# A change to a kernel

A Trainium2 kernel in Tile. Each change is traced through the code before it is run; then its result is given, and at the end why.

## The inputs

From the reference program:

~~~python
kernel_name = 'mk_conv_preact_d2_conv_nhwc64_970ad4'
~~~

The reference program's inputs, by name, type and shape:

~~~text
x: float32 [1, 512, 512, 64]
L0_conv_src_mask: int32 [1, 512]
L0_conv_norm_scale: float32 [64]
L0_conv_norm_bias: float32 [64]
L0_conv_Wl: float32 [64, 128]
L0_conv_bl: float32 [128]
L0_conv_Wr: float32 [64, 128]
L0_conv_br: float32 [128]
L0_conv_Wlg: float32 [64, 128]
L0_conv_blg: float32 [128]
L0_conv_Wrg: float32 [64, 128]
L0_conv_brg: float32 [128]
L0_conv_Wog: float32 [64, 128]
L0_conv_bog: float32 [128]
L0_conv_out_norm_scale: float32 [128]
L0_conv_out_norm_bias: float32 [128]
L0_conv_Wo: float32 [128, 64]
L0_conv_bo: float32 [64]
L1_conv_src_mask: int32 [1, 512]
L1_conv_norm_scale: float32 [64]
L1_conv_norm_bias: float32 [64]
L1_conv_Wl: float32 [64, 128]
L1_conv_bl: float32 [128]
L1_conv_Wr: float32 [64, 128]
L1_conv_br: float32 [128]
L1_conv_Wlg: float32 [64, 128]
L1_conv_blg: float32 [128]
L1_conv_Wrg: float32 [64, 128]
L1_conv_brg: float32 [128]
L1_conv_Wog: float32 [64, 128]
L1_conv_bog: float32 [128]
L1_conv_out_norm_scale: float32 [128]
L1_conv_out_norm_bias: float32 [128]
L1_conv_Wo: float32 [128, 64]
L1_conv_bo: float32 [64]
~~~

## The kernel

This version passes the check below.

~~~python
from contextlib import ExitStack
import concourse.bass as bass
import concourse.tile as tile
from concourse import mybir
from concourse._compat import with_exitstack
from concourse.masks import make_identity
F32 = mybir.dt.float32
I32 = mybir.dt.int32
AF = mybir.ActivationFunctionType
ALU = mybir.AluOpType
AX = mybir.AxisListType
PSUM = bass.MemoryType.PSUM
DRAM = bass.MemoryType.DRAM
P = 128
WIN = 4
NEAR = 2 * WIN + 1
S = 64
JC = 128
JW = 32
JU = 8
JQ = 4
NU = JC // JU
HB = 8
HA = 32
NB = 32
GN_EPS = 1e-5
LN_EPS = 1e-6
_NAMES = [
    "src_mask", "norm_scale", "norm_bias", "Wl", "bl", "Wr", "br", "Wlg", "blg", "Wrg", "brg",
    "Wog", "bog", "out_norm_scale", "out_norm_bias", "Wo", "bo",
]
def col(v: bass.AP) -> bass.AP:
    return v.rearrange("(p o) -> p o", o=1)
def row(v: bass.AP) -> bass.AP:
    return v.rearrange("(o n) -> o n", o=1)
def mid(v: bass.AP, n: int) -> bass.AP:
    p, c = v.shape
    return v.unsqueeze(1).broadcast_to([p, n, c])
def last(v: bass.AP, n: int) -> bass.AP:
    p, c = v.shape
    return v.unsqueeze(2).broadcast_to([p, c, n])
class Block:
    def __init__(self, s: int, lo: int, hi: int):
        self.s, self.lo, self.hi, self.m = s, lo, hi, hi - lo
def row_blocks(n: int) -> list:
    step = S - 2 * WIN
    starts = list(range(0, n - S, step)) + [n - S]
    blocks, done = [], 0
    for s in starts:
        hi = S if s + S == n else S - WIN
        blocks.append(Block(s, done - s, hi))
        done = s + hi
    return blocks
@with_exitstack
def tile_two_banded_layers(
    ctx: ExitStack,
    tc: tile.TileContext,
    x: bass.AP,
    layers: list,
    out: bass.AP,
):
    nc = tc.nc
    _, L, _, D = x.shape
    H = layers[0]["Wl"].shape[1]
    x, out = x[0], out[0]
    G = D // 2
    blocks = row_blocks(L)
    LH = L // 2
    const = ctx.enter_context(tc.tile_pool(name="const", bufs=1))
    sm = ctx.enter_context(tc.tile_pool(name="sm", bufs=2))
    dram = ctx.enter_context(tc.tile_pool(name="dram", bufs=1, space=DRAM))
    ps2 = ctx.enter_context(tc.tile_pool(name="ps2", bufs=2, space=PSUM))
    first = ctx.enter_context(ExitStack())
    ps = first.enter_context(tc.tile_pool(name="ps", bufs=3, space=PSUM))
    psa = first.enter_context(tc.tile_pool(name="psa", bufs=1, space=PSUM))
    mid_x = dram.tile([L, L, D], F32, name="mid_x")
    slab = S * (S + 2) * HA
    size = H // HA * slab
    left_of = dram.tile([len(blocks), size], F32, name="left_of")
    ident = const.tile([P, P], F32, name="ident")
    make_identity(nc, ident)
    all_ones = const.tile([P, P], F32, name="all_ones")
    nc.vector.memset(all_ones, 1.0)
    ones_row = const.tile([1, P], F32, name="ones_row")
    nc.vector.memset(ones_row, 1.0)
    same = const.tile([P, D], F32, name="same")
    nc.vector.tensor_tensor(same, ident[:, :D], ident[:, D:], ALU.add)
    pair = const.tile([P, G], F32, name="pair")
    nc.vector.tensor_reduce(pair, same.rearrange("p (g t) -> p g t", t=2), AX.X, ALU.add)
    nc.vector.tensor_scalar(
        same.rearrange("p (g t) -> p g t", t=2), last(pair, 2), 1.0 / (2.0 * L * L), None, ALU.mult
    )
    def one_bank():
        return ps.tile([P, 512], F32, tag="ps", name="bank")
    def two_banks():
        return ps2.tile([P, 1024], F32, tag="ps2", name="banks")
    def rsqrt(o: bass.AP, v: bass.AP):
        p, n = v.shape
        t = sm.tile([P, 3 * NB], F32, tag="rsqrt", name="rsqrt", bufs=1)[:p, :n]
        nc.vector.tensor_scalar(
            o.bitcast(I32), v.bitcast(I32), -0.5, float(0x5F3759DF), ALU.mult, ALU.add
        )
        nc.vector.tensor_tensor(t, o, o, ALU.mult)
        nc.vector.tensor_tensor(t, t, v, ALU.mult)
        nc.vector.scalar_tensor_tensor(t, t, -10.0 / 3.0, t, ALU.add, ALU.mult)
        nc.vector.scalar_tensor_tensor(o, t, 5.0, o, ALU.add, ALU.mult)
        nc.vector.tensor_tensor(t, o, o, ALU.mult)
        nc.vector.scalar_tensor_tensor(t, t, -27.0 / 1024.0, v, ALU.mult, ALU.mult)
        nc.vector.scalar_tensor_tensor(o, t, 0.5625, o, ALU.add, ALU.mult)
    PARTS = (
        ("right", 2 * H), ("left", 2 * H), ("gate", H), ("Wo", D), ("ob", 1), ("add", 2 * D),
        ("m", LH), ("m2", LH), ("near", NEAR * JQ),
    )
    n_pack = sum(n for _, n in PARTS)
    def views(pack: bass.AP) -> dict:
        r, at = {}, 0
        for nm, n in PARTS:
            r[nm] = pack[:, at : at + n]
            at += n
        r["near"] = r["near"].rearrange("p (d r) -> p d r", r=JQ)
        return r
    def rectangles(i0: int, i1: int):
        while i0 < i1:
            q, r = divmod(i0, JQ)
            if r or i1 - i0 < JQ:
                n = min(JQ - r, i1 - i0)
                yield q, q + 1, r, r + n
                i0 += n
            else:
                n = (i1 - i0) // JQ
                yield q, q + n, 0, JQ
                i0 += n * JQ
    def near_rows(d: int):
        return max(0, -d), L - max(0, d)
    def strided(v: bass.AP, at: int, q: int, r: int, step: int, n: int) -> bass.AP:
        return bass.AP(
            tensor=v.tensor, offset=v.offset + at, ap=[[JQ * step, q], [step, r], [1, n]]
        )
    def fetch_layer(i: int, w: dict, tmp) -> dict:
        def new(nm: str, shape: list, dt=F32):
            f[nm] = tmp.tile(shape, dt, name=f"{nm}_{i}")
            return f[nm]
        f = {}
        load = nc.scalar.dma_start
        new("raw", [P, 5 * H])
        new("ns", [P, 1])
        new("nb", [P, 1])
        for e in range(2):
            part = slice(e * D, (e + 1) * D)
            for n, nm in enumerate(("r", "rg", "l", "lg", "og")):
                load(f["raw"][part, n * H : (n + 1) * H], w[f"W{nm}"])
            load(f["ns"][part], col(w["norm_scale"]))
            load(f["nb"][part], col(w["norm_bias"]))
        new("brow", [1, 5 * H])
        for n, nm in enumerate(("r", "rg", "l", "lg", "og")):
            load(f["brow"][:, n * H : (n + 1) * H], row(w[f"b{nm}"]))
        load(new("osc", [H, 1]), col(w["out_norm_scale"]))
        load(new("obr", [H, 1]), col(w["out_norm_bias"]))
        load(new("wo", [H, D]), w["Wo"])
        load(new("bo", [1, D]), row(w["bo"]))
        load(new("mi", [1, L], I32), w["src_mask"])
        load(new("mq", [P, JQ], I32), w["src_mask"][0].rearrange("(q r) -> q r", r=JQ))
        nc.gpsimd.memset(new("ci", [P, NEAR, JQ], I32), 0)
        for k in range(NEAR):
            d = k - WIN
            for q0, q1, r0, r1 in rectangles(*near_rows(d)):
                at = JQ * q0 + r0 + d
                load(
                    f["ci"][q0:q1, k, r0:r1],
                    strided(w["src_mask"], at, q1 - q0, r1 - r0, 1, 1).rearrange(
                        "q r o -> q (r o)"
                    ),
                )
        return f
    def solve_layer(i: int, f: dict, r: dict, tmp, half: bass.AP):
        raw, brow = f["raw"], f["brow"]
        nc.vector.tensor_scalar(brow, brow, 1.0 / D, None, ALU.mult)
        hb = tmp.tile([P, P], F32, tag="hb", name=f"hb{i}")
        nc.vector.tensor_scalar(hb, half, f["nb"], None, ALU.mult)
        aug = tmp.tile([P, 5 * H], F32, tag="aug", name=f"aug{i}")
        nc.vector.tensor_scalar(aug, raw, f["ns"], None, ALU.mult)
        for nm, lo, hi in (("right", 0, 2), ("left", 2, 4), ("gate", 4, 5)):
            lo, hi = lo * H, hi * H
            pm = one_bank()[:, : hi - lo]
            nc.tensor.matmul(pm, lhsT=half, rhs=aug[:, lo:hi], start=True, stop=True)
            pb = one_bank()[:, : hi - lo]
            nc.tensor.matmul(pb, lhsT=hb, rhs=raw[:, lo:hi], start=True, stop=False)
            nc.tensor.matmul(pb, lhsT=ones_row, rhs=brow[:, lo:hi], start=False, stop=True)
            nc.vector.tensor_tensor(r[nm], aug[:, lo:hi], pm, ALU.subtract)
            nc.vector.tensor_tensor(r[nm], r[nm], pb, ALU.add)
        osc = f["osc"]
        tiny = tmp.tile([H, 1], F32, tag="tiny", name=f"tiny{i}")
        nc.vector.tensor_tensor(tiny, osc, osc, ALU.mult)
        nc.vector.tensor_scalar(tiny, tiny, 1e-37, None, ALU.is_lt)
        keep_os = tmp.tile([H, 1], F32, tag="keep_os", name=f"keep_os{i}")
        nc.vector.tensor_scalar(keep_os, tiny, -1.0, 1.0, ALU.mult, ALU.add)
        nc.vector.tensor_tensor(osc, osc, keep_os, ALU.mult)
        nc.vector.tensor_scalar(tiny, tiny, 1e-18, None, ALU.mult)
        nc.vector.tensor_tensor(osc, osc, tiny, ALU.add)
        inv = tmp.tile([H, 1], F32, tag="inv", name=f"inv{i}")
        nc.vector.reciprocal(inv, osc)
        nc.vector.tensor_tensor(r["ob"], f["obr"], inv, ALU.mult)
        nc.vector.tensor_scalar(r["Wo"], f["wo"], osc, None, ALU.mult)
        pb = one_bank()
        nc.tensor.matmul(pb[:, :D], lhsT=ones_row, rhs=f["bo"], start=True, stop=True)
        add = r["add"].rearrange("p (t c) -> p t c", c=D)
        nc.vector.tensor_copy(add[:, 0, :], pb[:, :D])
        if i == 0:
            bias = tmp.tile([P, G], F32, name="bias")
            nc.vector.tensor_reduce(
                bias, add[:, 0, :].rearrange("p (g t) -> p g t", t=2), AX.X, ALU.add
            )
            nc.vector.scalar_tensor_tensor(bias, bias, 0.5, total, ALU.mult, ALU.add)
            spread(shift, bias)
        op = ALU.add if i else ALU.subtract
        nc.vector.tensor_tensor(add[:, 0, :], add[:, 0, :], shift, op)
        nc.vector.tensor_copy(add[:, 1, :], add[:, 0, :])
        mf = tmp.tile([1, L], F32, tag="mf", name=f"mf{i}")
        nc.vector.tensor_copy(mf, f["mi"])
        pm = one_bank()
        nc.tensor.matmul(pm[:, :L], lhsT=ones_row, rhs=mf, start=True, stop=True)
        for e in range(2):
            part = slice(e * S, (e + 1) * S)
            for o in range(2):
                nc.vector.tensor_copy(
                    r["m"][part].rearrange("p (n o k) -> p o n k", o=2, k=2)[:, o],
                    pm[part, e * LH : (e + 1) * LH].rearrange(
                        "p (n k o) -> p o n k", o=2, k=2
                    )[:, o],
                )
        nc.vector.tensor_tensor(r["m2"], r["m"], r["m"], ALU.mult)
        near = r["near"]
        nc.vector.tensor_copy(near, f["ci"])
        nc.vector.tensor_tensor(near, near, near, ALU.mult)
        mq = tmp.tile([P, JQ], F32, tag="mqf", name=f"mqf{i}")
        nc.vector.tensor_copy(mq, f["mq"])
        nc.vector.tensor_tensor(near, near, mid(mq, NEAR), ALU.mult)
    def spread(o: bass.AP, v: bass.AP):
        nc.vector.tensor_copy(o.rearrange("p (g t) -> p g t", t=2), last(v, 2))
    ga = const.tile([P, D], F32, name="ga")
    gb = const.tile([P, D], F32, name="gb")
    shift = const.tile([P, D], F32, name="shift")
    total = const.tile([P, G], F32, name="total")
    def group_affine(mean: bass.AP, var: bass.AP, pool):
        ve = pool.tile([P, D], F32, name="g_ve")
        nc.vector.tensor_scalar(ve, var, GN_EPS, None, ALU.add)
        rsqrt(ga, ve)
        nc.vector.scalar_tensor_tensor(gb, mean, -1.0, ga, ALU.mult, ALU.mult)
    def input_stats():
        flat = x.rearrange("h w c -> (h w) c").rearrange("(p n) c -> p n c", p=P)
        per = L * L // P
        nt = min(128, per)
        n_t = per // nt
        with tc.tile_pool(name="gnx", bufs=3) as gx, tc.tile_pool(name="gns", bufs=1) as gs:
            st = gs.tile([P, G, n_t, 6], F32, name="gn_st")
            for t in range(n_t):
                xt = gx.tile([P, nt, D], F32, name="gn_x")
                nc.sync.dma_start(xt, flat[:, t * nt : (t + 1) * nt, :])
                for g in range(G):
                    nc.vector.bn_stats(st[:, g, t, :], xt[:, :, 2 * g : 2 * g + 2])
            mv = gs.tile([P, G, 2], F32, name="gn_mv")
            for g in range(G):
                nc.vector.bn_aggr(mv[:, g, :], st[:, g, :, :].rearrange("p t s -> p (t s)"))
            pm = one_bank()
            mean = gs.tile([P, G], F32, name="gn_mean")
            nc.vector.tensor_copy(mean, mv[:, :, 0])
            nc.tensor.matmul(pm[:, :G], lhsT=all_ones, rhs=mean, start=True, stop=True)
            tot = total
            nc.vector.tensor_scalar(tot, pm[:, :G], 1.0 / P, None, ALU.mult)
            dev = gs.tile([P, G], F32, name="gn_dev")
            nc.vector.tensor_tensor(dev, mean, tot, ALU.subtract)
            nc.vector.tensor_tensor(dev, dev, dev, ALU.mult)
            nc.vector.tensor_tensor(dev, dev, mv[:, :, 1], ALU.add)
            pv = one_bank()
            nc.tensor.matmul(pv[:, :G], lhsT=all_ones, rhs=dev, start=True, stop=True)
            var = gs.tile([P, G], F32, name="gn_var")
            nc.vector.tensor_scalar(var, pv[:, :G], 1.0 / P, None, ALU.mult)
            mc = gs.tile([P, D], F32, name="gn_mc")
            vc = gs.tile([P, D], F32, name="gn_vc")
            spread(mc, tot)
            spread(vc, var)
            group_affine(mc, vc, gs)
    pack = const.tile([P, n_pack], F32, name="pack")
    spare = dram.tile([P, n_pack], F32, name="spare")
    w = views(pack)
    with tc.tile_pool(name="setup", bufs=1) as tmp:
        half = tmp.tile([P, P], F32, name="half")
        nc.vector.memset(half, 0.0)
        for e in range(2):
            nc.vector.memset(half[e * D : (e + 1) * D, e * D : (e + 1) * D], 1.0 / D)
        nothing = tmp.tile([P, S * (S + 2) // 2], F32, name="nothing")
        nc.gpsimd.memset(nothing, 0.0)
        got = [fetch_layer(i, v, tmp) for i, v in enumerate(layers)]
        input_stats()
        z = left_of.rearrange("b (p n) -> (b p) n", n=S * (S + 2) // 2)
        for n in range(0, z.shape[0], P):
            nc.sync.dma_start(z[n : n + P], nothing[: min(P, z.shape[0] - n)])
        solve_layer(0, got[0], w, tmp, half)
        later_pack = tmp.tile([P, n_pack], F32, name="later_pack")
        solve_layer(1, got[1], views(later_pack), tmp, half)
        nc.sync.dma_start(spare, later_pack)
    class InOrder:
        def __init__(self, engine):
            self.engine = engine
        def __getattr__(self, name: str):
            f = getattr(self.engine, name)
            return lambda *a, **k: tc.keep_in_program_order(f(*a, **k))
    class en:
        tensor, vector, scalar, gpsimd, sync = map(
            InOrder, (nc.tensor, nc.vector, nc.scalar, nc.gpsimd, nc.sync)
        )
    keep = ctx.enter_context(tc.tile_pool(name="keep", bufs=1))
    RO = keep.tile([P, H // 2, 2 * JC - JW, 2], F32, name="RO")
    XR = [keep.tile([P, JU // 2, 2 * D + 1], F32, name=f"XR{i}") for i in range(3)]
    for t in XR:
        nc.vector.memset(t, 1.0)
    acc = psa.tile([P, 512], F32, name="acc")[:, : 2 * D + 1]
    later = dram.tile([len(blocks) * LH // JU, P, JU // 2, P], F32, name="later")
    zp = ctx.enter_context(tc.tile_pool(name="zp", bufs=12))
    ztp = ctx.enter_context(tc.tile_pool(name="ztp", bufs=3))
    ztg = ctx.enter_context(tc.tile_pool(name="ztg", bufs=2))
    lp = ctx.enter_context(tc.tile_pool(name="lp", bufs=2))
    wk = ctx.enter_context(tc.tile_pool(name="wk", bufs=3))
    onp = ctx.enter_context(tc.tile_pool(name="onp", bufs=1))
    gp = ctx.enter_context(tc.tile_pool(name="gp", bufs=3))
    class Unit:
        def __init__(self, at: int, blk: Block = None, j: int = 0, near: tuple = None):
            self.at, self.blk, self.j, self.near = at, blk, j, near
    def load(src: bass.AP, u: Unit):
        u.z = zp.tile([P, JU, D], F32, tag="z", name="z")
        if u.near is None:
            rows = slice(u.blk.s, u.blk.s + S)
            for e, j in enumerate((u.j, LH + u.j)):
                en.sync.dma_start(u.z[e * S : (e + 1) * S], src[rows, j : j + JU, :])
            return
        for n, k in enumerate(u.near):
            z, d = u.z[:, n * JQ : (n + 1) * JQ, :], k - WIN
            i0, i1 = near_rows(d)
            for q0, q1, r0, r1 in rectangles(i0, i1):
                at = ((JQ * q0 + r0) * (L + 1) + d * L) * D
                en.sync.dma_start(
                    z[q0:q1, r0:r1, :], strided(src, at, q1 - q0, r1 - r0, (L + 1) * D, D)
                )
            for q0, q1, r0, r1 in (*rectangles(0, i0), *rectangles(i1, L)):
                en.sync.dma_start(z[q0:q1, r0:r1, :], src[0:1, : r1 - r0, :])
    def affine(u: Unit):
        en.gpsimd.tensor_tensor(u.z, u.z, mid(ga, JU), ALU.mult)
        en.gpsimd.tensor_tensor(u.z, u.z, mid(gb, JU), ALU.add)
    def inner_stats(u: Unit, st: bass.AP, k: int):
        en.vector.bn_stats(st[:, k, :], u.z[:, 2 * k : 2 * k + 2, :].rearrange("p t c -> p c t"))
    def inner_norm(u: Unit):
        z = u.z.rearrange("p (k t) c -> p k t c", t=2)
        m = u.mean.unsqueeze(3).broadcast_to([P, JU // 2, 2, D])
        en.gpsimd.tensor_tensor(z, z, m, ALU.subtract)
        en.gpsimd.tensor_tensor(u.z, u.z, last(u.rs, D), ALU.mult)
    def transposed(u: Unit):
        u.t = ztp.tile([P, JU // 2, P], F32, tag="zT", name="zT")
        pt = one_bank()
        for k in range(JU // 2):
            en.tensor.transpose(
                pt[:, k * P : (k + 1) * P],
                u.z[:, 2 * k : 2 * k + 2, :].rearrange("p j c -> p (j c)"), ident,
            )
        en.scalar.activation(u.t.rearrange("c k p -> c (k p)"), pt, AF.Identity, bias=1.0)
        if u.near is None:
            en.sync.dma_start(later[u.at], u.t)
    def place(k: int, e: int) -> int:
        return k // 2 * 4 + 2 * e + k % 2
    def projected(u: Unit, q: int, w: bass.AP):
        pr = two_banks().rearrange("p (e k h) -> p e k h", e=2, k=JQ // 2)
        for k in range(JQ // 2):
            for e in range(2):
                part = slice(e * D, (e + 1) * D)
                en.tensor.matmul(
                    pr[:, e, k, :], lhsT=u.t[part, q // 2 + k, :], rhs=w[part],
                    start=True, stop=True,
                )
        return pr
    def right(u: Unit, q: int, w: dict):
        pr = projected(u, q, w["right"]).rearrange("p e k h -> p (e k) h")
        sg = wk.tile([P, JQ, H], F32, tag="sg", name="sg")
        en.scalar.activation(sg, pr[:, :, H:], AF.Sigmoid)
        en.vector.tensor_tensor(
            u.R[:, :, q : q + JQ, :],
            pr[:, :, :H].rearrange("p j (h t) -> p h j t", t=2),
            sg.rearrange("p j (h t) -> p h j t", t=2), ALU.mult,
        )
    def left(u: Unit, n: int, w: dict):
        k, q = u.near[n], n * JQ
        pr = projected(u, q, w["left"])
        sg = wk.tile([P, JQ, H], F32, tag="sg", name="sg")
        sv = sg.rearrange("p (k e) h -> p e k h", e=2)
        en.scalar.activation(sv, pr[:, :, :, H:], AF.Sigmoid)
        en.gpsimd.tensor_tensor(sg, sg, last(w["near"][:, k, :], H), ALU.mult)
        en.vector.tensor_tensor(sv, pr[:, :, :, :H], sv, ALU.mult)
        d = k - WIN
        i0, i1 = near_rows(d)
        for n, b in enumerate(blocks):
            for q0, q1, r0, r1 in rectangles(max(i0, b.s + b.lo), min(i1, b.s + b.hi)):
                i = JQ * q0 + r0 - b.s
                at = n * size + ((i + d) * S + i) * HA
                en.sync.dma_start(
                    bass.AP(
                        tensor=left_of.tensor, offset=left_of.offset + at,
                        ap=[
                            [JQ * (S + 1) * HA, q1 - q0], [(S + 1) * HA, r1 - r0],
                            [slab, H // HA], [1, HA],
                        ],
                    ),
                    sg[q0:q1, r0:r1, :].rearrange("q r (h x) -> q r h x", x=HA),
                )
    def take_left(n: int, h: int) -> bass.AP:
        A = lp.tile([P, S, HA], F32, tag="A", name="A")
        at = h * slab
        for e in range(2):
            en.sync.dma_start(
                A[e * S : (e + 1) * S].rearrange("p i h -> p (i h)"),
                left_of[n, at : at + S * S * HA].rearrange("(p x) -> p x", p=S),
            )
        return A
    def mix(c: int, A: bass.AP, h0: int, on_scalar: list):
        j0 = c % 2 * (JC - JW)
        R = RO[:, :, j0 : j0 + JC, :]
        pb = two_banks()
        ph = pb.rearrange("i (h j) -> i h j", j=JC)
        for turn in range(2):
            for h in range(HB // 2):
                for e in range(2):
                    part = slice(e * S, (e + 1) * S)
                    hh = (turn ^ e) * (HB // 2) + h
                    en.tensor.matmul(
                        ph[part, hh, :], lhsT=A[part, :, h0 % HA + hh],
                        rhs=R[part, (h0 + hh) // 2, :, hh % 2],
                        start=True, stop=True,
                    )
        q = HB // 4
        for n in range(2):
            o = R[:, h0 // 2 + n * q : h0 // 2 + (n + 1) * q]
            v = pb.rearrange("i (h t j) -> i h j t", t=2, j=JC)[:, n * q : (n + 1) * q]
            if on_scalar[n]:
                en.scalar.copy(o, v)
            else:
                en.vector.tensor_copy(o, v)
    class Out:
        def __init__(self, blk: Block, u: Unit):
            self.blk, self.at, self.j, self.RO = blk, u.at, u.j, u.R
    def out_stats(o: Out, st: bass.AP, k: int):
        en.vector.bn_stats(
            st[:, k, :], o.RO[:, :, 2 * k : 2 * k + 2, :].rearrange("p h j t -> p h t j")
        )
    def solve(w: dict, ins: list, outs: list, sti, sto):
        ni, no = len(ins) * JU, len(outs) * JU
        v = sm.tile([P, 3 * NB], F32, tag="var", name="var", bufs=1)[:, : ni + no]
        r = sm.tile([P, 3 * NB], F32, tag="rs", name="rs", bufs=3)[:, : ni + no]
        if ni:
            en.vector.tensor_scalar(
                v[:, :ni].rearrange("p (k t) -> p k t", t=2), sti[:, : ni // 2, 2::3],
                1.0 / D, LN_EPS, ALU.mult, ALU.add,
            )
            for n, u in enumerate(ins):
                u.rs = r[:, n * JU : (n + 1) * JU]
        if no:
            js = slice(outs[0].j, outs[0].j + no)
            vo = v[:, ni:]
            en.vector.scalar_tensor_tensor(
                vo.rearrange("p (k t) -> p k t", t=2), sto[:, :, 2::3], 1.0 / H,
                w["m2"][:, js].rearrange("p (k t) -> p k t", t=2), ALU.mult, ALU.mult,
            )
            en.vector.tensor_scalar(vo, vo, LN_EPS, None, ALU.add)
        rsqrt(r, v)
        if no:
            ro = r[:, ni:]
            nm = sm.tile([P, NB], F32, tag="nm", name="nm")
            en.vector.tensor_tensor(ro, ro, w["m"][:, js], ALU.mult)
            en.vector.scalar_tensor_tensor(
                nm.rearrange("p (k t) -> p k t", t=2), sto[:, :, 1::3], -1.0,
                ro.rearrange("p (k t) -> p k t", t=2), ALU.mult, ALU.mult,
            )
            for n, o in enumerate(outs):
                o.rs, o.nm = ro[:, n * JU : (n + 1) * JU], nm[:, n * JU : (n + 1) * JU]
    def norm(o: Out):
        o.on = onp.tile([P, JU, H], F32, tag="on", name="on")
        for j in range(JU):
            en.scalar.activation(
                o.on[:, j, :].rearrange("p (h t) -> p h t", t=2), o.RO[:, :, j, :],
                AF.Identity, bias=o.nm[:, j : j + 1], scale=o.rs[:, j : j + 1],
            )
    def recall(o: Out):
        o.t = ztg.tile([P, JU // 2, P], F32, tag="zg", name="zg")
        en.sync.dma_start(o.t, later[o.at])
    def gates(o: Out, w: dict):
        b = o.blk
        o.g = []
        pgs = [
            one_bank()[:, : 2 * JQ * b.m].rearrange("h (k p) -> h k p", p=b.m) for e in range(2)
        ]
        for e, pg in enumerate(pgs):
            part = slice(e * D, (e + 1) * D)
            en.tensor.matmul(
                pg, lhsT=w["gate"][part],
                rhs=o.t[part].rearrange("c k (e p) -> c (k e) p", e=2)[:, :, b.lo : b.hi],
                start=True, stop=True,
            )
        for pg in pgs:
            g = gp.tile([H, 2 * JQ * (S - WIN)], F32, tag="gate", name="gate")
            g = g[:, : 2 * JQ * b.m].rearrange("h (k p) -> h k p", p=b.m)
            en.scalar.activation(g, pg, AF.Sigmoid)
            o.g.append(g)
    def turned(o: Out, w: dict):
        b = o.blk
        o.zh = []
        for e in range(2):
            pt = one_bank()
            for k in range(JQ):
                en.tensor.transpose(
                    pt[:, k * P : (k + 1) * P], o.on[:, place(k, e), :], ident
                )
            zh = wk.tile([H, 2 * JQ * (S - WIN)], F32, tag="zh", name="zh")
            zh = zh[:, : 2 * JQ * b.m].rearrange("h (k p) -> h k p", p=b.m)
            en.vector.scalar_tensor_tensor(
                zh, pt.rearrange("h (k p) -> h k p", p=S)[:, :, b.lo : b.hi], w["ob"], o.g[e],
                ALU.add, ALU.mult,
            )
            o.zh.append(zh)
    def rows_of(v: bass.AP, o: Out, e: int):
        b, j = o.blk, e * LH + o.j
        return v[b.s + b.lo : b.s + b.hi, j : j + JU, :].rearrange("p (k t) c -> p k (t c)", t=2)
    def fetch(src: bass.AP, o: Out, w: dict, n: int):
        o.xr = XR[n % len(XR)]
        m = o.blk.m
        for e in range(2):
            en.sync.dma_start(o.xr[e * m : (e + 1) * m, :, : 2 * D], rows_of(src, o, e))
        f = o.xr[: 2 * m, :, : 2 * D]
        en.gpsimd.tensor_tensor(
            f, f, mid(w["add"][: 2 * m], JU // 2), ALU.add
        )
    def end(dst: bass.AP, o: Out, w: dict):
        m = o.blk.m
        po = one_bank()[: 2 * m, :].rearrange("i (j c) -> i j c", c=D)
        for k in range(JQ):
            for e in range(2):
                en.tensor.matmul(
                    po[:, 2 * k + e, :],
                    lhsT=o.zh[e][:, 2 * k : 2 * k + 2, :].rearrange("h e p -> h (e p)"),
                    rhs=w["Wo"], start=True, stop=True,
                )
        f = o.xr[: 2 * m, :, : 2 * D]
        en.vector.tensor_tensor(
            f, po.rearrange("i (k t) c -> i k (t c)", t=2), f, ALU.add
        )
        for e in range(2):
            en.sync.dma_start(rows_of(dst, o, e), o.xr[e * m : (e + 1) * m, :, : 2 * D])
    def sums(o: Out, first: bool, final: bool):
        m = o.blk.m
        for k in range(JU // 2):
            en.tensor.matmul(
                acc, lhsT=o.xr[: 2 * m, k, : 2 * D], rhs=o.xr[: 2 * m, k, :],
                start=first and k == 0, stop=final and k == JU // 2 - 1,
            )
    def layer(src: bass.AP, dst: bass.AP, w: dict, stats: bool):
        per = LH // JC
        n_chunks = len(blocks) * per
        LAG = NU + 12
        own = NU - JW // JU
        units, outs, lefts, mixes, looks, slabs = {}, {}, {}, {}, {}, {}
        for c in range(n_chunks):
            b, t0 = blocks[c // per], (c + 1) * NU
            for k in range(NU):
                t = c * NU + k
                units[t] = u = Unit(t, blk=b, j=c % per * JC + k * JU)
                j = k * JU if c % 2 == 0 else (JC + k * JU if k < own else JC - JW + (k - own) * JU)
                u.R = RO[:, :, j : j + JU, :]
            for f in range(NU):
                o = outs[c * NU + LAG + f] = Out(b, units[c * NU + (f + own) % NU])
                looks.setdefault(t0 + (7 + f if f > 3 else (8, 9, 9, 10)[f]), []).append(o)
            for n in range(H // HB):
                mixes.setdefault(t0 + n // 2, []).append((c, n * HB))
            for h in range(H // HA):
                slabs.setdefault(max(NU - 2, t0 + 2 * h - (2 if h > 1 else 10)), []).append((c, h))
        for n in range(0, NEAR, 2):
            lefts[n + 3] = Unit(n + 3, near=(n, min(n + 1, NEAR - 1)))
        first_t, last_t = min(outs), max(outs)
        def inputs(t: int) -> list:
            return [d[t] for d in (units, lefts) if t in d]
        A, sti, sto = {}, {}, None
        for t in range(-11, last_t + 3):
            for u in inputs(t + 11):
                load(src, u)
            if t + 2 in outs:
                recall(outs[t + 2])
            for c, h in slabs.get(t, []):
                A[c, h] = take_left(c // per, h)
            for o in looks.get(t, []):
                if sto is None:
                    sto = sm.tile([P, NB // 2, 6], F32, tag="sto", name="sto"), []
                st, os = sto
                for k in range(JU // 2):
                    out_stats(o, st[:, len(os) * (JU // 2) :], k)
                os.append(o)
            for u in inputs(t + 9):
                affine(u)
            if t in outs:
                gates(outs[t], w)
            if t in units:
                for q in range(0, JU, JQ):
                    right(units[t], q, w)
            if t in lefts:
                for n in range(len(set(lefts[t].near))):
                    left(lefts[t], n, w)
            for u in inputs(t + 3):
                inner_norm(u)
            for u in inputs(t + 1):
                transposed(u)
            if t in outs:
                turned(outs[t], w)
                fetch(src, outs[t], w, t)
            todo = []
            for u in inputs(t + 9):
                key = (t + 9) // 4
                if key not in sti:
                    sti[key] = sm.tile([P, 3 * NB // 4, 6], F32, tag="sti", name="sti", bufs=3), []
                st, us = sti[key]
                n = len(us) * (JU // 2)
                u.mean = st[:, n : n + JU // 2, 1::3]
                todo += [(u, st[:, n : n + JU // 2, :], k) for k in range(JU // 2)]
                us.append(u)
            for v in todo[: len(todo) // 2]:
                inner_stats(*v)
            if t - 1 in outs:
                end(dst, outs[t - 1], w)
            if stats and t - 2 in outs:
                sums(outs[t - 2], t - 2 == first_t, t - 2 == last_t)
            for v in todo[len(todo) // 2 :]:
                inner_stats(*v)
            if t % 4 == 2:
                st, us = sti.pop((t + 9) // 4, (None, []))
                so, os = sto or (None, [])
                sto = None
                if us or os:
                    solve(w, us, os, st, so)
            if t + 1 in outs:
                norm(outs[t + 1])
            for n, (c, h0) in enumerate(mixes.get(t, [])):
                mix(c, A[c, h0 // HA], h0, [True, n == 0])
    def mid_stats(sm):
        sums = sm.tile([P, 2], F32, tag="t_sums", name="t_sums")
        sq = sm.tile([P, P], F32, tag="t_sq", name="t_sq")
        nc.vector.tensor_copy(sums[:, 0:1], acc[:, 2 * D :])
        nc.vector.tensor_tensor(sq, acc[:, : 2 * D], ident, ALU.mult)
        nc.vector.tensor_reduce(sums[:, 1:2], sq, AX.X, ALU.add)
        rhs = sm.tile([P, 2, D], F32, tag="t_rhs", name="t_rhs")
        for i in range(2):
            nc.vector.tensor_scalar(rhs[:, i, :], same, sums[:, i : i + 1], None, ALU.mult)
        pm = one_bank()[:, : 2 * D]
        nc.tensor.matmul(
            pm, lhsT=all_ones, rhs=rhs.rearrange("p i c -> p (i c)"), start=True, stop=True
        )
        ev = sm.tile([P, 2 * D], F32, tag="t_ev", name="t_ev")
        nc.vector.tensor_copy(ev, pm)
        var = sm.tile([P, D], F32, tag="t_var", name="t_var")
        nc.vector.tensor_tensor(var, ev[:, :D], ev[:, :D], ALU.mult)
        nc.vector.tensor_tensor(var, ev[:, D:], var, ALU.subtract)
        nc.vector.tensor_scalar(var, var, 0.0, None, ALU.max)
        group_affine(ev[:, :D], var, sm)
    layer(x, mid_x, w, True)
    nc.sync.dma_start(pack, spare)
    with tc.tile_pool(name="ms", bufs=1) as ms:
        mid_stats(ms)
    first.close()
    ps = ctx.enter_context(tc.tile_pool(name="ps_all", bufs=4, space=PSUM))
    layer(mid_x, out, w, False)
_INS = ["x"] + [f"L{i}_conv_{n}" for i in range(2) for n in _NAMES]
def build(arrays):
    import concourse.bacc as _bacc
    nc = _bacc.Bacc("TRN2", target_bir_lowering=False, num_devices=1)
    aps = {}
    for name in _INS:
        a = arrays[f"in_{name}_dram"]
        aps[name] = nc.dram_tensor(
            f"in_{name}_dram", a.shape, mybir.dt.from_np(a.dtype), kind="ExternalInput"
        ).ap()
    out = nc.dram_tensor("out_0_dram", aps["x"].shape, F32, kind="ExternalOutput").ap()
    layers = [{n: aps[f"L{i}_conv_{n}"] for n in _NAMES} for i in range(2)]
    with tile.TileContext(nc) as tc:
        tile_two_banded_layers(tc, aps["x"], layers, out)
    return nc
def kernel(**inputs):
    import numpy as _np
    from concourse.bass_utils import run_bass_kernel_spmd as _run
    arrays = {f"in_{n}_dram": _np.ascontiguousarray(inputs[n]) for n in _INS}
    nc = build(arrays)
    r = _run(nc, [arrays], core_ids=[0])
    return r.results[0]["out_0_dram"]
~~~

## The check

Each version is built for the chip and then run in the instruction-level simulator with its race detector on. The run must end, and the outputs must be finite and agree with the reference within bounds. A version can fail by a data race, a semaphore race, a deadlock, NaN or inf, wrong values, a read of memory that it has not written, or a refusal by the build. The simulator fills memory that was never written with NaN and refuses most reads of bytes that still belong to an earlier tile. Tile gives a tile its slot at its first write; tiles of one tag take their slots in the order in which the code first writes them, while other ready work may be reordered; a deadlock over slots is found when the kernel is built.

## Change 1, to the kernel above

~~~diff
--- before.py
+++ after.py
@@ -94,19 +94,19 @@
         return ps.tile([P, 512], F32, tag="ps", name="bank")
     def two_banks():
         return ps2.tile([P, 1024], F32, tag="ps2", name="banks")
-    def rsqrt(o: bass.AP, v: bass.AP):
+    def rsqrt(o: bass.AP, v: bass.AP, eng=nc.vector):
         p, n = v.shape
         t = sm.tile([P, 3 * NB], F32, tag="rsqrt", name="rsqrt", bufs=1)[:p, :n]
         nc.vector.tensor_scalar(
             o.bitcast(I32), v.bitcast(I32), -0.5, float(0x5F3759DF), ALU.mult, ALU.add
         )
-        nc.vector.tensor_tensor(t, o, o, ALU.mult)
-        nc.vector.tensor_tensor(t, t, v, ALU.mult)
-        nc.vector.scalar_tensor_tensor(t, t, -10.0 / 3.0, t, ALU.add, ALU.mult)
-        nc.vector.scalar_tensor_tensor(o, t, 5.0, o, ALU.add, ALU.mult)
-        nc.vector.tensor_tensor(t, o, o, ALU.mult)
-        nc.vector.scalar_tensor_tensor(t, t, -27.0 / 1024.0, v, ALU.mult, ALU.mult)
-        nc.vector.scalar_tensor_tensor(o, t, 0.5625, o, ALU.add, ALU.mult)
+        eng.tensor_tensor(t, o, o, ALU.mult)
+        eng.tensor_tensor(t, t, v, ALU.mult)
+        eng.scalar_tensor_tensor(t, t, -10.0 / 3.0, t, ALU.add, ALU.mult)
+        eng.scalar_tensor_tensor(o, t, 5.0, o, ALU.add, ALU.mult)
+        eng.tensor_tensor(t, o, o, ALU.mult)
+        eng.scalar_tensor_tensor(t, t, -27.0 / 1024.0, v, ALU.mult, ALU.mult)
+        eng.scalar_tensor_tensor(o, t, 0.5625, o, ALU.add, ALU.mult)
     PARTS = (
         ("right", 2 * H), ("left", 2 * H), ("gate", H), ("Wo", D), ("ob", 1), ("add", 2 * D),
         ("m", LH), ("m2", LH), ("near", NEAR * JQ),
@@ -467,12 +467,12 @@
                 w["m2"][:, js].rearrange("p (k t) -> p k t", t=2), ALU.mult, ALU.mult,
             )
             en.vector.tensor_scalar(vo, vo, LN_EPS, None, ALU.add)
-        rsqrt(r, v)
+        rsqrt(r, v, en.gpsimd)
         if no:
             ro = r[:, ni:]
             nm = sm.tile([P, NB], F32, tag="nm", name="nm")
-            en.vector.tensor_tensor(ro, ro, w["m"][:, js], ALU.mult)
-            en.vector.scalar_tensor_tensor(
+            en.gpsimd.tensor_tensor(ro, ro, w["m"][:, js], ALU.mult)
+            en.gpsimd.scalar_tensor_tensor(
                 nm.rearrange("p (k t) -> p k t", t=2), sto[:, :, 1::3], -1.0,
                 ro.rearrange("p (k t) -> p k t", t=2), ALU.mult, ALU.mult,
             )
~~~

### Trace

1. The diff, hunk by hunk.
 - `def rsqrt(o, v, eng=nc.vector)`: a new parameter, with its default bound when the function is defined.
 - Seven lines in the body of `rsqrt` go from `nc.vector` to `eng`. They touch `o`, `v` and `t` (pool `sm`, tag "rsqrt", bufs=1). The first line, the bitcast `tensor_scalar`, stays on `nc.vector`.
 - In `solve`, the call becomes `rsqrt(r, v, en.gpsimd)`: tags "var" (bufs=1) and "rs" (bufs=3).
 - In `solve`, `ro *= m` and the line that makes `nm` go to `en.gpsimd`: tags "nm" (bufs=2) and "sto" (bufs=2), and `w["m"]` in `pack`.

2. Names. `nc = tc.nc` stands at the head of the function, before `def rsqrt`, so the default exists. `en` is defined after the setup and before the first `layer(...)`; `solve` uses it only when called. `group_affine` calls `rsqrt(ga, ve)` and keeps the Vector engine, both in `input_stats` and in `mid_stats`. `InOrder.__getattr__` forwards any method name with its arguments. Closed.

3. Can GpSimd reach every operand? The Trainium skill's PSUM page says that GpSimd cannot touch PSUM.
 - `v`, `r`, `t`, `nm` and `sto` come from `sm`, which is created without a space and so lies in SBUF.
 - `w["m"]` is a view of `pack`, in `const`, also SBUF.
 - The PSUM data behind `w["m"]`, `pm` in `solve_layer`, was copied into `r["m"]` by the Vector engine.
 
 No PSUM operand appears.

4. Are the instructions legal on GpSimd? `tensor_tensor` with mult is already used there on fp32 by `affine`. `scalar_tensor_tensor` is new on this engine: immediate scalars, fp32 in and out, one [P,n] or [P,16,2] pattern with steps, for example `sto[:, :, 1::3]`. The integer bit trick, which depends on a write conversion to int32, stays on Vector. The Trainium skill does not say whether `scalar_tensor_tensor` exists on GpSimd; no printed line refuses it. This remains a residual doubt for the build.

5. Shapes. For a solve with 4 inputs and 32 outputs' columns: no = 4*8 = 32, `sto` is [P,16,6], `sto[:, :, 1::3]` is [P,16,2], and `ro` and `nm` as (k t) are [P,16,2]. At t = 2, the inputs 8, 9, 9L, 10, 11, 11L give ni = 48, so r is [P,48] within 3*NB = 96. These are the same shapes as before; only the engine differs.

6. Data flow between engines. `nc.vector.tensor_scalar` writes `o` through an int32 view, then GpSimd reads `o` as fp32. Is that ordered? It is the same tile `r`, so the access history records a read after write and a semaphore follows. `t` is written and read in place on GpSimd, element on element. The skill's GPSIMD page warns that consecutive Pool instructions do not order its cores; `t` is a tile, so the access history records these conflicts too and semaphores follow. `norm` on ScalarE reads `o.rs` and `o.nm`, now from GpSimd; tracked as well. No race.

7. Slots of the small tags. The next `solve` first writes "var" after the previous `rsqrt` has read `v` on GpSimd; those reads come earlier in the code. "rsqrt" with one slot is reused by a first write that follows the old tile's last read on the same in-order engine. The last reader of "sto" becomes GpSimd, and with two slots a later group's writes wait on an earlier instruction. All of these waits point backwards in the program.

8. Could the longer in-order GpSimd queue close a cycle with a wait that points forwards? `zp` has 12 slots. Loads run in the order 0,1,2,3,3L,4,5,5L,6,7,7L,8 and fill them, so load 9 (issued at t = -2) waits for the transpose of unit 0 (t = -1). Such loads do wait on later code, so they need tracing.
 - 9L waits for transpose 1 (t = 0); 10 for 2 (t = 1); 11 for 3 and 11L for 3L (t = 2); 12 for 4 (t = 3); 13 for 5 and 14 for 5L (t = 4); 15 for 6 (t = 5); 16 for 7 and 17 for 7L (t = 6); 18 for 8 (t = 7).
 - A transpose of u needs `inner_norm(u)`, which GpSimd does two iterations earlier.

9. Solve at t = 2. GpSimd must finish `affine(11L)` before it in the queue. That needs load 11L, then transpose 3L at t = 2, which needs `inner_norm(3L)` at t = 0. The solve also waits for Vector through `inner_stats` of 11L and through `right(2)`; neither needs load 12 or later. After the solve comes `affine(12)` at t = 3: load 12 waits for transpose 4, whose `inner_norm(4)` ran at t = 1. No cycle.

10. Does `left(3)` at t = 3 tie in? Its GpSimd multiply sits behind `affine(12)`. Transpose 4 on PE sits behind the two `projected` groups of `left(3)`, which need only the "ps2" slots of `right(3)`, freed by ScalarE and Vector. So transpose 4 does not wait for that multiply, and no solve lies between.

11. At t = 4, the second "sg" of `right(4)` needs a slot held until a `left_of` write, which stands on the sync queue behind load 14, hence behind transpose 5L. PE reaches that transpose after the matmuls of `right(4)`; these need PSUM slots freed after the GpSimd multiplies of t = 3. It then closes.

12. Solve at t = 6. It needs `affine(15)`, so load 15, so transpose 6 at t = 5, whose norm ran at t = 3. Vector's `right(6)` may wait for the `left(5)` writes, behind load 16 and so behind transpose 7, whose `inner_norm(7)` ran at t = 4. Neither depends on the solve's GpSimd work. From about load 19 on, the awaited transposes are already in the past: load 19 (t = 8) waits for 9 (t = 8, normed at t = 6), load 21 (t = 10) for 10 (t = 9). In steady state 10 live units plus one new one fit in 12.

13. Latency to consumers: solve at t = 6 serves units 12 to 15, and `inner_norm(12)` comes at t = 9 on the same queue, later. `norm(outs[t + 1])` comes after `solve` in the same iteration. Program order holds.

14. A, the `lp` slabs: h = 2 is taken at t0+2 after the mixes of h = 0 at t0 and t0+1, and the next chunk's h = 0 at t0+6 after h = 2's at t0+5. No wait on the solve points forwards there.

15. Values. The three refinement lines and the -1.0 multiply keep operators, constants and operand order. All tiles are fp32, and the elementwise path of GpSimd computes in fp32, so results differ by rounding at most. Every tile read was written first under the same name.

16. Weighing. No race, slot cycle, shape fault or unwritten read was found. The riskiest new piece is `scalar_tensor_tensor` on GpSimd, for a possible refusal by the build. For the queue, the riskiest access is the solve standing before `affine(12)`, closed by `inner_norm(4)` at t = 1. The forecast is a pass, with a build refusal as the main alternative.

Verdict before the run: it passes the check (chance of passing: 72 in 100).

### Result

The version was refused by the build.

~~~text
ValueError: I-1063: Engine Pool is invalid for TensorScalarPtr instruction. Must be DVE. A scalar_tensor_tensor runs only on the Vector engine (DVE), and the compiler refuses the program. Use nc.vector.scalar_tensor_tensor
  line 640, in layer: solve(w, us, os, st, so)
  line 470, in solve: rsqrt(r, v, en.gpsimd)
  line 105, in rsqrt: eng.scalar_tensor_tensor(t, t, -10.0 / 3.0, t, ALU.add, ALU.mult)
  line 307, in <lambda>: return lambda *a, **k: tc.keep_in_program_order(f(*a, **k))
~~~

## Trying a fix

Step 4 left this open: "scalar_tensor_tensor is new on this engine". The message settles it: Pool is invalid for TensorScalarPtr at line 105, the first such line in `rsqrt`. Three more follow there, and one makes `nm` in `solve`; those five return to Vector, the `tensor_tensor` lines stay on GpSimd.

~~~diff
--- before.py
+++ after.py
@@ -103,9 +103,9 @@
         eng.tensor_tensor(t, o, o, ALU.mult)
         eng.tensor_tensor(t, t, v, ALU.mult)
-        eng.scalar_tensor_tensor(t, t, -10.0 / 3.0, t, ALU.add, ALU.mult)
-        eng.scalar_tensor_tensor(o, t, 5.0, o, ALU.add, ALU.mult)
+        nc.vector.scalar_tensor_tensor(t, t, -10.0 / 3.0, t, ALU.add, ALU.mult)
+        nc.vector.scalar_tensor_tensor(o, t, 5.0, o, ALU.add, ALU.mult)
         eng.tensor_tensor(t, o, o, ALU.mult)
-        eng.scalar_tensor_tensor(t, t, -27.0 / 1024.0, v, ALU.mult, ALU.mult)
-        eng.scalar_tensor_tensor(o, t, 0.5625, o, ALU.add, ALU.mult)
+        nc.vector.scalar_tensor_tensor(t, t, -27.0 / 1024.0, v, ALU.mult, ALU.mult)
+        nc.vector.scalar_tensor_tensor(o, t, 0.5625, o, ALU.add, ALU.mult)
     PARTS = (
         ("right", 2 * H), ("left", 2 * H), ("gate", H), ("Wo", D), ("ob", 1), ("add", 2 * D),
@@ -473,5 +473,5 @@
             nm = sm.tile([P, NB], F32, tag="nm", name="nm")
             en.gpsimd.tensor_tensor(ro, ro, w["m"][:, js], ALU.mult)
-            en.gpsimd.scalar_tensor_tensor(
+            en.vector.scalar_tensor_tensor(
                 nm.rearrange("p (k t) -> p k t", t=2), sto[:, :, 1::3], -1.0,
                 ro.rearrange("p (k t) -> p k t", t=2), ALU.mult, ALU.mult,
~~~

No `scalar_tensor_tensor` remains on GpSimd; the four `tensor_tensor` lines use a form that `affine` already runs there. Values and tiles are unchanged. The new risk is the handover between both engines inside one solve: Vector now waits for GpSimd work that stands earlier in the code, such as `affine(u)` and `inner_norm(u)`. None of it needs Vector work after the solve, so no cycle is expected; a scheduling deadlock over slots is the main remaining doubt. Chance of passing: 87 in 100.

The patched version passed the check.

The patched version passed: the build accepts it, and no race, deadlock or wrong value appeared; it was not run on a chip. The patch cures the fault for the check. Five of the nine lines that the change moved are Vector instructions again, so only four `tensor_tensor` lines stay on GpSimd, and each solve now hands work back and forth between the two engines. Neither the `rsqrt` lines nor the `nm` line was tested alone.

## Why change 1 failed

The deciding rule comes from the build's message: the fused form `scalar_tensor_tensor` is legal only on the Vector engine. That `tensor_tensor` is accepted on both engines is shown by the passing kernel and by the patched version. In the passing kernel the four such lines in `rsqrt` and the `nm` line were issued on `nc.vector` and `en.vector`; that choice of engine protected them.

On a chip. The build refuses this version, so no program exists and nothing reaches a chip.

The trace in hindsight. Step 4 reached the right place and left it open; step 16 named a build refusal as the main alternative but still forecast a pass. The printed code gave a warning: every `scalar_tensor_tensor` in the passing kernel is on `nc.vector` or `en.vector`, while the compute calls that it writes on `gpsimd` are `memset` and `tensor_tensor`. An instruction with no use on the new engine should have weighed more than the queue tracing of steps 8 to 14, which had no bearing on the refusal.

Step 15 says "three refinement lines"; seven lines moved, four of them `scalar_tensor_tensor`. Step 12 counts load 19 among those whose awaited transposes are "already in the past", but `load` stands at the head of iteration t = 8 and `transposed` of unit 9 comes later in that same iteration; load 20 is the first for which the phrase holds. Step 7 says that the "rsqrt" slot is reused on the same engine, but `group_affine` reads its tile on Vector before the first `solve` writes one on Pool; that wait crosses engines, though it still points backwards. None of these slips bears on the refusal. Step 2 was right about the default argument, and step 3 about SBUF operands.

In the patched version the last read of `t` in every `rsqrt` call is on Vector, so from one `solve` to the next the wait for that slot crosses engines too. The run found no deadlock there.

To carry over. When a change moves work from the Vector engine to GpSimd, check each method separately for legality on the new engine: here `tensor_tensor` was accepted and `scalar_tensor_tensor` was refused by the build.
